# A change to a kernel

A Trainium2 kernel in raw Bass. Each change is traced through the code before it is run; then its result is given, and at the end why.

## The inputs

The reference program's inputs, by name, type and shape:

~~~text
L0_attn_hidden_states: float32 [4, 2048, 256]
L0_attn_in_proj_w: float32 [1024, 256]
L0_attn_conv_w: float32 [512, 4]
L0_attn_conv_b: float32 [512]
L0_attn_x_proj_w: float32 [96, 512]
L0_attn_dt_proj_w: float32 [512, 64]
L0_attn_dt_proj_b: float32 [512]
L0_attn_A_log: float32 [512, 16]
L0_attn_D_param: float32 [512]
L0_attn_out_proj_w: float32 [256, 512]
L0_ffn_w1_w: float32 [1024, 256]
L0_ffn_w1_s: float32 [1024]
L0_ffn_w2_w: float32 [1024, 256]
L0_ffn_w2_s: float32 [1024]
L0_ffn_h1_w: float32 [1024, 1024]
L0_ffn_h1_s: float32 [1024]
L0_ffn_h2_w: float32 [1024, 1024]
L0_ffn_h2_s: float32 [1024]
L0_ffn_w3_w: float32 [256, 1024]
L0_ffn_w3_s: float32 [256]
~~~

## The kernel

This version passes the check below. Parts that the changes do not touch are left out, as marked.

~~~python
import concourse.bass as bass
from concourse import mybir
from contextlib import ExitStack
import numpy as np
F32 = mybir.dt.float32
F32R = mybir.dt.float32r
BF16 = mybir.dt.bfloat16
I32 = mybir.dt.int32
ALU = mybir.AluOpType
ACT = mybir.ActivationFunctionType
P = 128
BATCH, SEQ, DM = 4, 2048, 256
DI, NS, DTR, TAPS = 512, 16, 64, 4
DH = 1024
NT = 512
TILES_B = SEQ // NT
TILES = BATCH * TILES_B
KM, KI, KH = DM // P, DI // P, DH // P
SUB = NT // P
GD, GN = 32, 4
QN = NS // GN
JC = P // GD
NK = KI * QN
# ... lines 24 to 30 stand in the diff
class Tile:
    def __init__(self, b, tt):
        self.b, self.tt = b, tt
    def count(self, per_tile, n):
        return self.b * (self.OF_STEP * per_tile) + (self.tt * per_tile + n)
# ... lines 36 to 45 left out
def exists(t):
    return t.number() is None or 0 <= t.number() < TILES
# ... lines 48 to 58 left out
DT_SLOTS = (24, 38, 54, 6)
Z_SLOTS = range(26, 26 + KI * KM)
ROWS_SLOTS = (42, 44, 46, 50, 54)
ROWS = len(ROWS_SLOTS)
X_SLOTS = (47, 48, 49, 49, 51, 52, 53, 53)
# ... lines 64 to 74 stand in the diff
    for back in range(1, len(places)):
        if places[(n - back) % len(places)] == places[n]:
            return n - back
def at_group(t, n):
    return (t, n) if n < NG else (t.following(), n - NG)
def dt_places(t, i, offset):
    for c in range(KI):
        if i == (DT_SLOTS[c] + offset) % NG:
            wraps = DT_SLOTS[c] + offset >= NG
            yield (t if c == KI - 1 or wraps else t.following()), c
def mamba_stage(nc, sems, xT, x, in_wT, conv_w, conv_b, xp_wT, dt_wT, dt_b, A_log, D_param, out_wT,
                fold, spread, ident, d_rows, du_rows, x1):
    ctx = ExitStack()
    with ctx:
        def sb(name, shape, dt=F32):
            return ctx.enter_context(nc.sbuf_tensor(name, shape, dt))
        def sem(name):
            return sems.enter_context(nc.semaphore(name))
        w_in = sb("w_in", [P, KM, 2 * DI])
        w_xp = sb("w_xp", [P, KI, DTR + 2 * NS])
# ... lines 95 to 100 stand in the diff
        taps = sb("taps", [P, KI, TAPS])
        cb = sb("cb", [P, KI])
        dtb = sb("dtb", [P, KI])
        dpar = sb("dpar", [P, KI])
        a_neg = sb("a_neg", [P, NG])
        zeros = sb("zeros", [P, KI * (TAPS - 1)])
        xT_sb = sb("xT_sb", [P, KM, NT])
        x_nat = sb("x_nat", [P, SUB, DM])
        res = sb("res", [P, SUB, DM])
        xb = sb("xb", [P, KI, TAPS - 1 + NT])
# ... lines 111 to 117 stand in the diff
        sp_r = [sb(f"sp_r{i}", [P, NT]) for i in range(2)]
        db = sb("db", [P, DBSTEPS, JC, NT])
        h = sb("h", [P, HSTEPS, JC, NT])
        hc = sb("hc", [P, HCSTEPS, JC, NT])
# ... lines 122 to 126 left out
        xd = sb("xd", [DTR, NT])
        bc = [sb(f"bc{i}", [P, NT], F32R) for i in range(2)]
        bank = [ctx.enter_context(nc.psum_tensor(f"bank{i}", [P, NT], F32)) for i in range(8)]
        p_mm, p_dt, p_b, p_y, decays = bank[0:2], bank[2], bank[3], bank[4], bank[5:8]
        weights_in = sem("weights_in")
        zeroed = sem("zeroed")
        a_exp = sem("a_exp")
        consts = sem("consts")
        xT_in, x_in, x1_out = sem("xT_in"), sem("x_in"), sem("x1_out")
        x_mm, z_mm, conv_mm, xd_mm, rows_mm, dt_mm, out_mm = (
            sem(s) for s in ("x_mm", "z_mm", "conv_mm", "xd_mm", "rows_mm", "dt_mm", "out_mm"))
        x_sb, z_sb, conv_sb, xd_sb, xd_lo, rows_sb, dt_sb, out_sb = (
            sem(s) for s in ("x_sb", "z_sb", "conv_sb", "xd_sb", "xd_lo", "rows_sb", "dt_sb", "out_sb"))
        halo, silu_u, silu_z = sem("halo"), sem("silu_u"), sem("silu_z")
        sp_act = sem("sp_act")
        sp_dve = sem("sp_dve")
        delta, du = sem("delta"), sem("du")
        d_in = [sem("d_in0"), sem("d_in1")]
        du_in = [sem("du_in0"), sem("du_in1")]
        d_out, du_out = ([sem(f"{s}_out{i}") for i in range(2)] for s in ("d", "du"))
        b_bc = sem("b_bc")
        decay = sem("decay")
        db_dve, db_pool = sem("db_dve"), sem("db_pool")
        scanned = sem("scanned")
# ... lines 151 to 161 stand in the diff
        @block.sync
        def _(sp):
            for dst, src in (
                (w_in[:], in_wT.rearrange("(k p) e -> p k e", p=P)),
                (w_xp[:], xp_wT.rearrange("(k p) e -> p k e", p=P)),
                (w_dt[:], dt_wT),
                (w_out[:], out_wT.rearrange("(k p) e -> p k e", p=P)),
# ... lines 169 to 171 left out
                (dpar[:], D_param),
                (a_neg[:], A_log),
                (fold_w[:], fold),
                (db[:, 0, 0:2, :].rearrange("p a t -> p (a t)")[DTR:P], spread),
                (db[:, 1, 0, 0:P], ident),
            ):
                sp.dma_start(dst, src).then_inc(weights_in, 16)
            def load_xT(t):
                sp.dma_start(xT_sb[:], xT[t.b, :, t.tt * NT:(t.tt + 1) * NT]
                             .rearrange("(k p) t -> p k t", p=P)).then_inc(xT_in, 16)
            def copies(t, c):
                k = c % 2
                sp.wait_ge(delta, t.count(KI, c + 1))
                sp.dma_start(d_rows[k], sp_r[k][:]).then_inc(d_out[k], 16)
                sp.wait_ge(du, t.count(KI, c + 1))
                sp.dma_start(du_rows[k], sp_w[k][:]).then_inc(du_out[k], 16)
                sp.wait_ge(decay, t.count(NG, GC * (c - 1) + DECAY0))
                sp.sem_inc(waited, 1)
                sp.wait_ge(d_out[k], t.count(32, 16 * (c // 2 + 1)))
                for nn in range(GN):
                    sp.dma_start(d_bc[k][nn * GD:(nn + 1) * GD, :, :],
# ... lines 193 to 199 stand in the diff
                    sp.dma_start(du_bc[k][nn * GD:(nn + 1) * GD, :, :],
                                 du_rows[k].rearrange("(j d) t -> d j t", d=GD)).then_inc(du_in[k], 16)
            def load_next(t):
                sp.wait_ge(x_mm, t.count(KI, KI))
                sp.sem_inc(waited, 1)
                sp.wait_ge(z_mm, t.count(KI, KI))
                sp.sem_inc(waited, 1)
# ... lines 207 to 212 left out
            def tile(t):
                nxt = t.following()
                rows = slice(t.tt * NT, (t.tt + 1) * NT)
                sp.wait_ge(out_sb, t.count(SUB, OUT0))
                sp.sem_inc(waited, 1)
                sp.dma_start(x_nat[:], x[t.b, rows, :].rearrange("(s p) c -> p s c", p=P)).then_inc(x_in, 16)
                copies(t, 3)
                if exists(nxt):
                    copies(nxt, 0)
                if exists(nxt.following()):
                    load_next(nxt)
                if exists(nxt):
                    copies(nxt, 1)
                    copies(nxt, 2)
                sp.wait_ge(ln_out, t.count(SUB, 2 * SUB))
                sp.sem_inc(waited, 1)
                sp.dma_start(x1[t.b, rows, :].rearrange("(s p) c -> p s c", p=P), res[:]).then_inc(x1_out, 16)
# ... lines 230 to 234 left out
            sp.wait_ge(x1_out, 16 * TILES + 16)
        @block.tensor
        def _(pe):
            pe.wait_ge(weights_in, 16 * WEIGHTS)
            pe.wait_ge(consts, 2)
            pe.sem_inc(folded, FOLDED0)
            def x_product(t, j, k):
# ... lines 242 to 248 left out
                last = pe.matmul(p_mm[X_BANK[j]][:], w_in[:, k, j * P:(j + 1) * P], xT_sb[:, k, :],
                                 start=k == 0, stop=k == KM - 1)
                if k == KM - 1:
                    last.then_inc(x_mm, 1)
            def z_product(t, j, k):
                if k == 0:
                    if j >= 2:
                        pe.wait_ge(z_sb, t.count(KI, j - 1))
                    elif j == 1:
                        pe.wait_ge(xd_sb, t.count(2, 2))
                        pe.wait_ge(xd_lo, t.count(1, 1))
                last = pe.matmul(p_mm[(1 + j) % 2][:], w_in[:, k, DI + j * P:DI + (j + 1) * P], xT_sb[:, k, :],
                                 start=k == 0, stop=k == KM - 1)
                if k == KM - 1:
                    last.then_inc(z_mm, 1)
            def conv_product(t, j, k):
                if k == 0:
# ... lines 266 to 269 left out
                    elif not is_first(t):
                        pe.wait_ge(out_sb, SeqTile(t.b, t.tt - 2).count(SUB, 3 + j + OUT0))
                last = pe.matmul(p_mm[j % 2][:], w_conv[:, j, k, :], xb[:, j, k:k + NT],
                                 start=k == 0, stop=k == TAPS - 1)
                if k == TAPS - 1:
                    last.then_inc(conv_mm, 1)
            def front(t, i):
                par = t.tt % 2
                if i in CONV_SLOTS:
                    conv_product(t, *divmod(i - CONV_SLOTS.start, TAPS))
                if i in XD_SLOTS:
                    k = i - XD_SLOTS.start
                    if k == 0:
                        pe.wait_ge(conv_sb, t.count(KI, KI))
                        pe.wait_ge(silu_u, t.count(1, 1))
                    last = pe.matmul(p_mm[0][0:DTR + 2 * NS, :], w_xp[:, k, :], uz[par][:, k, :],
                                     start=k == 0, stop=k == KI - 1)
                    if k == KI - 1:
                        last.then_inc(xd_mm, 1)
                if i in Z_SLOTS:
                    z_product(t, *divmod(Z_SLOTS.index(i), KM))
                if i in ROWS_SLOTS:
                    rows(t, ROWS_SLOTS.index(i))
# ... lines 293 to 300 stand in the diff
                    pe.wait_ge(xd_lo, t.count(1, 1))
                    pe.wait_ge(z_sb, t.count(KI, 3 + r))
                else:
                    pe.wait_ge(rows_sb, t.count(ROWS, 2 if r == 2 else r))
                    if r > 2 and exists(nxt):
                        pe.wait_ge(x_sb, nxt.count(KI, 1 if r == 3 else 3))
                spread_rows(p_mm[ROWS_BANK[r]], t, ROWS_OF[r], rows_mm)
            def spread_rows(dst, t, which, done):
                pe.matmul(dst[:], spread_w[:, which, :], bc[t.tt % 2][DTR:P, :], start=True, stop=True).then_inc(done, 1)
            def early(t, i):
                for use, slot in enumerate(X_SLOTS):
                    if i == slot:
                        x_product(t, *divmod(use, KM))
            def spread_b(t, k):
                c, q = divmod(k, QN)
# ... lines 316 to 333 stand in the diff
                        pe.wait_ge(out_sb, t.count(SUB, s - 1 + OUT0))
                    elif not exists(nxt):
                        pe.wait_ge(out_sb, t.count(SUB, OUT0))
                    elif s == 0 and exists(nxt.following()):
                        pe.wait_ge(x_sb, nxt.following().count(KI, KI))
                    else:
# ... lines 340 to 357 stand in the diff
                        front(nxt, i)
# ... lines 359 to 364 stand in the diff
                        if exists(t):
                            project(t, *part)
                    if n % JC == FOLD_AFTER % JC:
                        now, g = at_group(t, n - FOLD_AFTER)
                        if exists(now):
# ... lines 370 to 377 left out
        def _(act):
# ... lines 379 to 383 left out
            act.sem_inc(decay, DECAY0)
            def front(t, i):
                par = t.tt % 2
                for j in range(KI):
                    if i == Z_SLOTS[KM * j + KM - 1] + 1:
                        act.wait_ge(z_mm, t.count(KI, j + 1))
                        act.activation(uz[par][:, KI + j, :], p_mm[(1 + j) % 2][:], ACT.Copy).then_inc(z_sb, 1)
                    if i == CONV_SLOTS.start + TAPS * j + TAPS:
                        act.wait_ge(conv_mm, t.count(KI, j + 1))
                        act.activation(uz[par][:, j, :], p_mm[j % 2][:], ACT.Identity,
                                       bias=cb[:, j:j + 1]).then_inc(conv_sb, 1)
                if i == SILU_Z_SLOT:
                    act.wait_ge(z_sb, t.count(KI, KI))
                    act.activation(uz[par][:, KI:], uz[par][:, KI:], ACT.Silu).then_inc(silu_z, 1)
                    act.preload_act_table_set(EXP_LN)
                elif i == SILU_U_SLOT:
                    act.wait_ge(conv_sb, t.count(KI, KI))
                    act.activation(uz[par][:, 0:KI], uz[par][:, 0:KI], ACT.Silu).then_inc(silu_u, 1)
                    act.preload_act_table_set(EXP_LN)
                elif i == XD_SLOTS.stop:
                    act.wait_ge(xd_mm, t.count(1, 1))
                    act.activation(xd[:], p_mm[0][0:DTR, :], ACT.Copy).then_inc(xd_sb, 1)
                    act.activation(bc[par][DTR:DTR + 2 * NS, :], p_mm[0][DTR:DTR + 2 * NS, :],
                                   ACT.Copy).then_inc(xd_sb, 1)
                elif i - 1 in ROWS_SLOTS:
# ... lines 409 to 416 stand in the diff
                        dst = c_rows[:, q, :]
                    act.activation(dst, p_mm[ROWS_BANK[r]][:], ACT.Copy).then_inc(rows_sb, 1)
            def softplus(t, c, step):
                k, x_ps = c % 2, p_dt
                n = t.count(4 * KI, 4 * c)
                if step == 1:
                    act.wait_ge(dt_mm, t.count(KI, c + 1))
                    if not (is_first(t) and c == 0):
                        act.wait_ge(delta, t.count(KI, c))
                    act.activation(sp_e[:], x_ps[:], ACT.Abs, bias=dtb[:, c:c + 1]).then_inc(sp_act, 1)
                    act.wait_ge(sp_act, n + 1)
                    act.activation(sp_e[:], sp_e[:], ACT.Exp, scale=-1.0).then_inc(sp_act, 1)
                elif step == 2:
                    if not is_first(t) or c > 1:
                        act.wait_ge(d_in[k], t.count(2 * COPIES, COPIES * (c // 2)))
                        act.wait_ge(du, t.count(KI, c - 1))
                    act.activation(sp_r[k][:], x_ps[:], ACT.Relu, bias=dtb[:, c:c + 1]).then_inc(dt_sb, 1)
                    if not is_first(t) or c > 1:
                        act.wait_ge(du_in[k], t.count(2 * COPIES, COPIES * (c // 2)))
                    act.wait_ge(sp_act, n + 2)
                    act.activation(sp_w[k][:], sp_e[:], ACT.Identity, bias=1.0).then_inc(sp_act, 1)
# ... lines 438 to 443 stand in the diff
                        if not is_first(t):
                            act.wait_ge(conv_mm, SeqTile(t.b, -1).count(KI, KI))
                        act.activation(xb[:, :, 0:TAPS - 1],
                                       zeros[:].rearrange("p (k w) -> p k w", k=KI),
                                       ACT.Copy).then_inc(halo, 1)
                    else:
                        act.wait_ge(conv_mm, SeqTile(t.b, t.tt - 1).count(KI, KI))
                        act.wait_ge(x_sb, SeqTile(t.b, t.tt - 1).count(KI, KI))
                        act.activation(xb[:, :, 0:TAPS - 1], xb[:, :, NT:NT + TAPS - 1],
                                       ACT.Copy).then_inc(halo, 1)
                for j in range(KI):
                    if i == X_SLOTS[KM * j + KM - 1] + 1:
                        act.wait_ge(halo, t.count(1, 1))
                        act.wait_ge(x_mm, t.count(KI, j + 1))
                        act.activation(xb[:, j, TAPS - 1:], p_mm[X_BANK[j]][:], ACT.Copy).then_inc(x_sb, 1)
            def decay_of(t, g):
                c, j = g // GC, g % JC
                if g % GC == 0:
                    act.wait_ge(d_in[c % 2], t.count(2 * COPIES, COPIES * (c // 2 + 1)))
                act.wait_ge(scanned, t.count(NG, holder_before(DECAY_BANK, g) + 1 + SCANNED0))
                act.activation(decays[DECAY_BANK[g]][:], d_bc[c % 2][:, j, :], ACT.Exp,
                               scale=a_neg[:, g:g + 1]).then_inc(decay, 1)
            def save(t, k):
                act.wait_ge(scanned, t.count(NG, JC * (k + 1) + SCANNED0))
                src = (zeros[:, 0:JC] if t.tt == TILES_B - 1 else
                       h[:, H_SLOT[k], :, NT - 1:NT].rearrange("p a b -> p (a b)"))
                act.activation(state[:, JC * k:JC * (k + 1)], src, ACT.Copy).then_inc(saved, 1)
            def norm(t, i):
# ... lines 472 to 477 left out
                elif i == 11:
                    act.wait_ge(ln_pool, t.count(N_NEWTON, N_NEWTON))
                    for s in range(SUB):
                        act.activation(res[:, s, :], res[:, s, :], ACT.Identity, scale=y4[:, s:s + 1],
                                       bias=nb4[:, s:s + 1]).then_inc(ln_out, 1)
            for i in range(X_SLOTS[0], X_SLOTS[-1] + 2):
                early(OPENING, i)
            def tile(t):
                nxt = t.following()
                for i in range(NG):
                    n = OFF + i
                    now, g = at_group(t, n + EXP_LEAD)
                    if exists(now):
                        decay_of(now, g)
                    if n % JC == 1:
                        now, g = at_group(t, n - 1 - JC)
                        if exists(now):
                            save(now, g // JC)
                    if exists(t):
                        norm(t, i)
                    if exists(nxt):
                        front(nxt, i)
                    for step in (1, 2, 3):
# ... lines 501 to 508 stand in the diff
                    tile(SeqTile(b, tt))
            for t in LAST_ROW:
                tile(t)
            for i in (7, 11):
                norm(PAST, i)
        @block.gpsimd
        def _(pool):
            pool.memset(zeros[:], 0.0).then_inc(zeroed, 1)
            pool.sem_inc(hc_done, HC0)
            pool.sem_inc(db_pool, POOL0)
            def times_c(t, k):
                q = k % QN
                pool.wait_ge(scanned, t.count(NG, JC * (k + 1) + SCANNED0))
                if k < QN:
                    pool.wait_ge(rows_sb, t.count(ROWS, q + 2 if q else 1))
                pool.wait_ge(folded, t.count(NK, k - HCSTEPS + 1 + FOLDED0))
# ... lines 525 to 552 stand in the diff
                    pool.sem_inc(waited, 1)
                var = mv[:, :, 1:2].rearrange("p a b -> p (a b)")
                mean = mv[:, :, 0:1].rearrange("p a b -> p (a b)")
                pool.wait_ge(ln_act, t.count(2, 2))
                pool.sem_inc(waited, 1)
                pool.tensor_scalar(var4[:], var, EPS, 1.0, ALU.add, ALU.mult).then_inc(ln_pool, 1)
                pool.tensor_tensor(a4[:], y4[:], y4[:], ALU.mult).then_inc(ln_pool, 1)
                done(2)
                pool.tensor_tensor(a4[:], a4[:], var4[:], ALU.mult).then_inc(ln_pool, 1)
                done(3)
                pool.tensor_scalar(a4[:], a4[:], -0.5, 1.5, ALU.mult, ALU.add).then_inc(ln_pool, 1)
                done(4)
                pool.tensor_tensor(y4[:], y4[:], a4[:], ALU.mult).then_inc(ln_pool, 1)
                done(5)
                pool.tensor_tensor(nb4[:], mean, y4[:], ALU.mult).then_inc(ln_pool, 1)
                done(6)
                pool.tensor_scalar(nb4[:], nb4[:], -1.0, 0.0, ALU.mult, ALU.add).then_inc(ln_pool, 1)
            def tile(t):
                nxt = t.following()
                for i in range(NG):
# ... lines 573 to 593 stand in the diff
                    tile(SeqTile(b, tt))
            for t in LAST_ROW:
                tile(t)
            norm(PAST)
        @block.vector
        def _(dve):
            dve.wait_ge(weights_in, 16 * WEIGHTS)
            ident_sb = db[:, 1, 0, 0:P]
            dve.tensor_copy(spread_w, db[:, 0, 0:2, :].rearrange("p a (g m) -> p (a g) m", m=P)[DTR:P])
# ... lines 603 to 608 stand in the diff
            dve.tensor_scalar(a_neg[:], a_neg[:], -1.0, None, ALU.mult).then_inc(consts, 1)
            dve.memset(res[:], 0.0).then_inc(out_sb, OUT0)
# ... lines 611 to 617 stand in the diff
                dve.wait_ge(b_bc, t.count(KI * QV, QV * c + q + 1))
# ... lines 619 to 626 stand in the diff
                dve.wait_ge(decay, t.count(NG, g + 1 + DECAY0))
                if j == 0:
# ... lines 629 to 638 stand in the diff
                k = c % 2
                if step == 4:
                    dve.wait_ge(sp_act, t.count(4 * KI, 4 * c + 4))
                    dve.scalar_tensor_tensor(out=p_dt[:], in0=sp_w[k][:], scalar=-1.0, in1=p_dt[:],
                                             op0=ALU.add, op1=ALU.subtract).then_inc(sp_dve, 1)
                elif step == 5:
                    dve.wait_ge(sp_dve, t.count(2 * KI, 2 * c + 1))
                    dve.scalar_tensor_tensor(out=sp_e[:], in0=p_dt[:], scalar=0.0, in1=sp_e[:],
                                             op0=ALU.max, op1=ALU.subtract).then_inc(sp_dve, 1)
            def low_rows(t):
                rows = bc[t.tt % 2]
# ... lines 650 to 665 stand in the diff
                    s = i - STATS_SLOT
                    if s == 0:
                        dve.wait_ge(out_sb, t.count(SUB, OUT0))
                    dve.bn_stats(stats[:, s, :], res[:, s, :]).then_inc(ln_dve, 1)
                elif i == AGGR_SLOT:
                    dve.wait_ge(ln_dve, t.count(2 * SUB, SUB))
                    dve.sem_inc(waited, 1)
                    for s in range(SUB):
                        dve.bn_aggr(mv[:, s, :], stats[:, s, :]).then_inc(ln_dve, 1)
            def tile(t):
                nxt = t.following()
                for i in range(NG):
                    n = OFF + i
                    if exists(t):
                        norm(t, i)
                    now, g = at_group(t, n)
                    if exists(now):
                        scan(now, g)
                    if n % JC == 0:
                        now, g = at_group(t, n + JC)
                        if exists(now) and g // JC % QN < QV:
                            times_b(now, g // JC)
                    for step in (4, 5):
                        for now, c in dt_places(t, i, step):
                            if exists(now):
# ... lines 691 to 705 stand in the diff
                    tile(SeqTile(b, tt))
            for t in LAST_ROW:
                tile(t)
            for i in range(AGGR_SLOT + 1):
                norm(PAST, i)
N_RSTD = 3 + 4 * 4
def rstd_step(dve, n, var4, y4, a4):
    if n == 0:
        return dve.tensor_scalar(var4[:], var4[:], EPS, None, ALU.add)
    if n == 1:
        return dve.tensor_scalar(a4[:].bitcast(I32), var4[:].bitcast(I32), 1, None, ALU.logical_shift_right)
    if n == 2:
        return dve.tensor_scalar(y4[:].bitcast(I32), a4[:].bitcast(I32), -1.0, RSQRT_SEED, ALU.mult, ALU.add)
    if n % 4 == 3:
        return dve.tensor_tensor(a4[:], y4[:], y4[:], ALU.mult)
    if n % 4 == 0:
        return dve.tensor_tensor(a4[:], a4[:], var4[:], ALU.mult)
    if n % 4 == 1:
        return dve.tensor_scalar(a4[:], a4[:], -0.5, 1.5, ALU.mult, ALU.add)
    return dve.tensor_tensor(y4[:], y4[:], a4[:], ALU.mult)
W_COLS = (2 * KM + 2 * KH) * DH + KH * DM
W1_AT, W2_AT, H1_AT, H2_AT, W3_AT = 0, KM * DH, 2 * KM * DH, (2 * KM + KH) * DH, (2 * KM + 2 * KH) * DH
def ffn_stage(nc, sems, ctx, split, branch, weights, x1, scales, s3, ident, out):
# ... lines 729 to 731 left out
    def sb(name, shape, dt=F32):
        return ctx.enter_context(nc.sbuf_tensor(tag + name, shape, dt))
    def sem(name):
        return sems.enter_context(nc.semaphore(tag + name))
    x_nat = [sb(f"x_nat{i}", [P, SUB, DM]) for i in range(2)]
    x_t = [[sb(f"x_t{i}{j}", [P, KM, NT], WT) for j in range(parts)] for i in range(2)]
    acts = [[sb(f"act{i}{j}", [P, KH, NT], WT) for j in range(parts)] for i in range(2)]
    hring = [sb(f"h{i}", [P, NT]) for i in range(3)] if split else None
    silu_t = [sb(f"silu{i}", [P, NT]) for i in range(2)]
    res = sb("res", [P, SUB, DM])
    sc = sb("sc", [P, 4, KH])
    s3b = sb("s3b", [P, DM])
# ... lines 744 to 747 left out
    bank = [ctx.enter_context(nc.psum_tensor(f"{tag}bank{i}", [P, NT], F32)) for i in range(8)]
    p_w1, p_w2, p_h, p_o = bank[0:2], bank[2:4], bank[4:6], bank[6:8]
    consts_in, stored = sem("consts_in"), sem("stored")
    x_in = [sem("x_in0"), sem("x_in1")]
    tr_mm, w1_mm, w2_mm, h_mm, o_mm = (sem(s) for s in ("tr_mm", "w1_mm", "w2_mm", "h_mm", "o_mm"))
    xt_hi, xt_lo = sem("xt_hi"), sem("xt_lo")
    silu, gate, gelu = sem("silu"), sem("gate"), sem("gelu")
    hi, lo = sem("hi"), sem("lo")
    scaled, summed = sem("scaled"), sem("summed")
    ln_dve, ln_out = sem("ln_dve"), sem("ln_out")
    waited = sem("waited")
# ... lines 759 to 761 left out
    def exists(t):
        return not isinstance(t.b, int) or t.b < STEPS
# ... lines 764 to 766 left out
    def _(sp):
        def body():
# ... lines 769 to 772 left out
            def load(t):
                row = t.b * (2 * NT) + t.tt * NT
                sp.dma_start(x_nat[t.tt][:], x1[bass.ds(row, NT), :].rearrange("(s p) c -> p s c", p=P))\
                  .then_inc(x_in[t.tt], 16)
            def tile(t):
                if exists(t.following()):
                    sp.wait_ge(summed, t.count(SUB, SUB))
                    sp.sem_inc(waited, 1)
                    load(t.following())
                sp.wait_ge(ln_out, t.count(SUB, SUB))
                sp.sem_inc(waited, 1)
                sp.dma_start(out[bass.ds(t.b * (2 * NT) + t.tt * NT, NT), :]
                             .rearrange("(s p) c -> p s c", p=P), res[:]).then_inc(stored, 16)
# ... lines 786 to 794 left out
    def _(pe):
        def body():
            pe.wait_ge(consts_in, 16 * 6)
            def product(dst, n_k, w_at, ins, rows_w, cols, wait=None):
                for k in range(n_k):
                    if wait:
                        wait(k)
                    for j in range(parts):
                        last = pe.matmul(dst, weights[:, w_at + k * rows_w + cols:w_at + k * rows_w + cols + P],
                                         ins[j][:, k, :], start=k == 0 and j == 0,
                                         stop=k == n_k - 1 and j == parts - 1)
                return last
            def transposes(t):
                pe.wait_ge(x_in[t.tt], t.b * 16 + 16)
                for k in range(KM):
                    if t is not first:
                        pe.wait_ge(scaled, PairTile(t.b, t.tt - 1).count(SUB, SUB))
                    for s in range(SUB):
                        last = pe.transpose(p_o[k][:, s * P:(s + 1) * P], x_nat[t.tt][:, s, k * P:(k + 1) * P],
                                            idn[:])
                    last.then_inc(tr_mm, 1)
            def gated(t):
                pe.wait_ge(xt_lo if split else xt_hi, t.count(KM, KM))
                for m in range(KH):
                    pe.wait_ge(silu, t.count(KH, m + 1))
                    product(p_w1[m % 2][:], KM, W1_AT, x_t[t.tt], DH, m * P).then_inc(w1_mm, 1)
                    pe.wait_ge(gate, t.count(KH, m + 1))
                    product(p_w2[m % 2][:], KM, W2_AT, x_t[t.tt], DH, m * P).then_inc(w2_mm, 1)
            def hidden(t, layer):
                w_at = (H1_AT, H2_AT)[layer]
                done = lo if split else (gate, gelu)[layer]
                def arrived(k):
                    if split:
                        pe.wait_ge(lo, t.count(L3, layer * KH + k + 1))
                    elif layer == 0:
                        pe.wait_ge(gate, t.count(KH, k + 1 + 2))
# ... lines 831 to 838 left out
            def output(t):
                for s in range(SUB):
# ... lines 841 to 845 left out
                    for k in range(KH):
# ... lines 847 to 851 left out
                        for j in range(parts):
                            last = pe.matmul(p_o[s % 2][:, 0:DM], acts[0][j][:, k, s * P:(s + 1) * P],
                                             weights[:, W3_AT + k * DM:W3_AT + (k + 1) * DM],
                                             start=k == 0 and j == 0, stop=k == KH - 1 and j == parts - 1)
                    last.then_inc(o_mm, 1)
# ... lines 857 to 871 left out
    def _(act):
        def body():
            act.wait_ge(consts_in, 16 * 6)
            act.sem_inc(silu, 2)
            act.sem_inc(gelu, 2)
            def transposed(t):
                for k in range(KM):
                    act.wait_ge(tr_mm, t.count(KM, k + 1))
                    act.activation(x_t[t.tt][0][:, k, :], p_o[k][:], ACT.Copy).then_inc(xt_hi, 1)
            def high(t, c):
                if c < KH:
                    act.wait_ge(gate, t.count(KH, c + 1 + 2))
                else:
                    act.wait_ge(gelu, t.count(2 * KH, c - KH + 1 + 2))
                act.activation(acts[(c // KH) % 2][0][:, c % KH, :], hring[c % 3][:], ACT.Copy).then_inc(hi, 1)
            def gated(t):
                for m in range(KH):
                    act.wait_ge(w1_mm, t.count(KH, m + 1))
                    if m > 1 or t is not first:
                        act.wait_ge(gate, t.count(KH, m - 2 + 1 + 2))
# ... lines 892 to 897 left out
            def hidden(t, layer):
                for m in range(KH):
                    c = (layer + 1) * KH + m
                    act.wait_ge(h_mm, t.count(2 * KH, layer * KH + m + 1))
                    if split:
                        act.wait_ge(lo, t.count(L3, c - 2))
                        dst = hring[c % 3][:]
                    else:
                        dst = acts[1 - layer][0][:, m, :]
# ... lines 907 to 926 left out
    def _(dve):
        def body():
            dve.wait_ge(consts_in, 16 * 6)
            dve.sem_inc(gate, 2)
            dve.sem_inc(scaled, 4)
            dve.sem_inc(summed, 4)
            dve.sem_inc(stored, 16)
            def transposed(t):
                if split:
                    for k in range(KM):
                        dve.wait_ge(xt_hi, t.count(KM, k + 1))
                        dve.tensor_tensor(x_t[t.tt][1][:, k, :], p_o[k][:], x_t[t.tt][0][:, k, :].bitcast(F32),
                                          ALU.subtract).then_inc(xt_lo, 1)
            def low(t, c):
                a = acts[(c // KH) % 2]
                dve.wait_ge(hi, t.count(L3, c + 1))
                dve.tensor_tensor(a[1][:, c % KH, :], hring[c % 3][:], a[0][:, c % KH, :].bitcast(F32),
                                  ALU.subtract).then_inc(lo, 1)
            def gated(t):
                for m in range(KH):
# ... lines 947 to 950 left out
                    dst = hring[m % 3][:] if split else acts[0][0][:, m, :]
                    dve.scalar_tensor_tensor(out=dst, in0=p_w2[m % 2][:], scalar=sc[:, 1, m:m + 1],
                                             in1=silu_t[m % 2][:], op0=ALU.mult, op1=ALU.mult).then_inc(gate, 1)
# ... lines 954 to 963 left out
            def residual(t):
                for s in range(SUB):
                    dve.wait_ge(o_mm, t.count(SUB, s + 1))
                    if s == 0:
                        dve.wait_ge(stored, t.count(16, 16))
                    dve.tensor_tensor(res[:, s, :], p_o[s % 2][:, 0:DM], s3b[:], ALU.mult).then_inc(scaled, 1)
                    dve.wait_ge(scaled, t.count(SUB, s + 1 + 4))
                    dve.tensor_tensor(res[:, s, :], res[:, s, :], x_nat[t.tt][:, s, :], ALU.add).then_inc(summed, 1)
# ... lines 972 to 1012 left out
def round_weights(nc, sems, ctx, a, flag):
# ... lines 1014 to 1017 left out
    weights = ctx.enter_context(nc.sbuf_tensor("weights_r", [P, W_COLS], F32R))
    with ExitStack() as own:
        stage = [own.enter_context(nc.sbuf_tensor(f"stage{i}", [P, DH], F32)) for i in range(ring)]
        lost = [own.enter_context(nc.sbuf_tensor(f"lost{i}", [P, DH], BF16)) for i in range(2)]
        ones = own.enter_context(nc.sbuf_tensor("ones", [P, P], BF16))
        losses = own.enter_context(nc.sbuf_tensor("losses", [P, 1], F32))
        total = own.enter_context(nc.psum_tensor("total", [P, NT], F32))
        loaded = [sems.enter_context(nc.semaphore(f"w_loaded{i}")) for i in range(ring)]
        ones_set, rounded, took, counted, summed, checked = (
            sems.enter_context(nc.semaphore(s)) for s in
            ("ones_set", "w_rounded", "w_took", "w_counted", "w_summed", "w_checked"))
        with nc.Block() as block:
# ... lines 1030 to 1058 left out
            def _(pe):
                pe.wait_ge(ones_set, 1)
                for i in range(n):
                    pe.wait_ge(took, i + 1)
                    first_col = 0
                    while first_col < cols[i]:
                        width = min(NT, cols[i] - first_col)
                        last = pe.matmul(total[:, 0:width], ones[:], lost[i % 2][:, first_col:first_col + width],
# ... lines 1067 to 1071 left out
def load_float32_weights(nc, sems, ctx, a, branch):
    weights = ctx.enter_context(nc.sbuf_tensor("weights_f32", [P, W_COLS], F32))
# ... lines 1074 to 1144 left out
~~~

## The check

Each version is built for the chip and then run in the instruction-level simulator with its race detector on. The run must end, and the outputs must be finite and agree with the reference within bounds. A version can fail by a data race, a semaphore race, a deadlock, NaN or inf, wrong values, a read of memory that it has not written, or a refusal by the build. The simulator fills memory that was never written with NaN and refuses most reads of bytes that still belong to an earlier tile.

## Change 1, to the kernel above

~~~diff
--- before.py
+++ after.py
@@ -24,7 +24,7 @@
 NG = NK * JC
 GC = QN * JC
 HSTEPS, DBSTEPS, HCSTEPS = 3, 2, 2
-QV = QN - 1
+QV, JV = QN - 1, 2
 EPS = 1e-5
 EXP_LN = "natural_log_exp_and_others"
 RSQRT_SEED = float(0x5F3759DF)
@@ -64,11 +64,12 @@
 ROWS_OF = (QN, QV, QN + 1, QN + 2, QN + 3)
 ROWS_BANK, X_BANK = (1, 0, 1, 0, 1), (0, 1, 1, 0)
 FOLD_AFTER = 10
-SKIP_AFTER, GATE_AFTER = GC - JC + FOLD_AFTER + 1, GC - JC + FOLD_AFTER + 3
+GATE_AFTER = GC - JC + FOLD_AFTER + 2
 SILU_Z_SLOT = 40
 OUT_SLOTS = {55: ((0, 0, 2),), 56: ((1, 0, 2),), 57: ((0, 3, 3), (1, 3, 3)), 59: ((2, 0, 3),), 60: ((3, 0, 3),)}
 SUM_SLOTS = (58, 59, 61, 62)
 EXP_LEAD = 2
+COPY_B_AFTER = 3
 DECAY_BANK = [g % 3 if g < NG - 1 else 1 for g in range(NG)]
 H_SLOT = [k % HSTEPS if k < NK - 1 else 1 for k in range(NK)]
 def holder_before(places, n):
@@ -95,6 +96,8 @@
         w_out = sb("w_out", [P, KI, DM])
         w_conv = sb("w_conv", [P, KI, TAPS, P])
         fold_w = sb("fold_w", [P, GD])
+        w_skip = sb("w_skip", [P, KI, P])
+        w_id = sb("w_id", [P, 2, P])
         w_dt = sb("w_dt", [DTR, DI])
         w_spread = sb("w_spread", [P, 2 * QN, P], F32R)
         spread_w = w_spread[DTR:P]
@@ -111,7 +114,7 @@
         uz = [sb(f"uz{i}", [P, 2 * KI, NT]) for i in range(2)]
         d_bc = [sb(f"d_bc{i}", [P, JC, NT]) for i in range(2)]
         du_bc = [sb(f"du_bc{i}", [P, JC, NT]) for i in range(2)]
-        b_row = sb("b_row", [P, NT])
+        b_row = sb("b_row", [P, 2, NT])
         c_rows = sb("c_rows", [P, QN, NT])
         sp_e = sb("sp_e", [P, NT])
         sp_w = [sb(f"sp_w{i}", [P, NT]) for i in range(2)]
@@ -151,11 +154,13 @@
         saved = sem("saved")
         hc_done = sem("hc_done")
         folded = sem("folded")
-        y_sb, gated = sem("y_sb"), sem("gated")
+        gated = sem("gated")
+        b_sb = sem("b_sb")
+        dx_mm = sem("dx_mm")
         ln_dve, ln_act, ln_pool, ln_out = sem("ln_dve"), sem("ln_act"), sem("ln_pool"), sem("ln_out")
         waited = sem("waited")
         N_NEWTON = 7
-        DECAY0, SCANNED0, SAVED0, HC0, FOLDED0, DVE0, POOL0, OUT0 = 2 * GC, 2 * JC, NK, QN, HCSTEPS, 2 * QV, 2, SUB + 1
+        DECAY0, SCANNED0, SAVED0, HC0, FOLDED0, DVE0, POOL0, OUT0, GATED0 = 2 * GC, 2 * JC, NK, QN, HCSTEPS, 2 * QV, 4, SUB + 1, 1
         COPIES = 16 * GN
         block = ctx.enter_context(nc.Block())
         WEIGHTS = 12
@@ -193,7 +198,7 @@
                                  d_rows[k].rearrange("(j d) t -> d j t", d=GD)).then_inc(d_in[k], 16)
                 sp.wait_ge(db_dve, t.count(KI * QV, QV * (c - 1) + DVE0))
                 sp.sem_inc(waited, 1)
-                sp.wait_ge(db_pool, t.count(KI, c - 1 + POOL0))
+                sp.wait_ge(db_pool, t.count(2 * KI, 2 * (c - 1) + POOL0))
                 sp.sem_inc(waited, 1)
                 sp.wait_ge(du_out[k], t.count(32, 16 * (c // 2 + 1)))
                 for nn in range(GN):
@@ -293,8 +298,13 @@
             def step_sizes(t, c):
                 pe.wait_ge(xd_sb, t.count(2, 2))
                 if not (is_first(t) and c == 0):
-                    pe.wait_ge(sp_dve, t.count(2 * KI, 2 * c))
+                    pe.wait_ge(delta, t.count(KI, c))
                 pe.matmul(p_dt[:], w_dt[:, c * P:(c + 1) * P], xd[:], start=True, stop=True).then_inc(dt_mm, 1)
+            def step_sum(t, c):
+                pe.wait_ge(dt_sb, t.count(KI, c + 1))
+                pe.wait_ge(sp_dve, t.count(2 * KI, 2 * c + 2))
+                pe.matmul(p_dt[:], w_id[:, 0, :], sp_r[c % 2][:], start=True, stop=False)
+                pe.matmul(p_dt[:], w_id[:, 1, :], sp_e[:], start=False, stop=True).then_inc(dx_mm, 1)
             def rows(t, r):
                 nxt = t.following()
                 if r < 2:
@@ -316,18 +326,21 @@
                 if k == 0:
                     pe.wait_ge(xd_lo, t.count(1, 1))
                 pe.wait_ge(db_dve, t.count(KI * QV, QV * c + q + DVE0))
+                if k == QN:
+                    pe.wait_ge(b_sb, t.count(1, 1))
                 spread_rows(p_b, t, q, b_bc)
             def fold_step(t, k):
                 c, q = divmod(k, QN)
                 if q == 0:
-                    pe.wait_ge(y_sb, t.count(KI, c + 1))
+                    pe.wait_ge(gated, t.count(KI, c + GATED0))
+                    pe.matmul(p_y[:], w_skip[:, c, :], uz[t.tt % 2][:, c, :], start=True, stop=False)
                 pe.wait_ge(hc_done, t.count(NK, k + 1 + HC0))
                 for j in range(JC):
                     last = pe.matmul(p_y[GD * j:GD * j + GD, :], fold_w[:], hc[:, k % HCSTEPS, j, :],
-                                     start=q == 0, stop=q == QN - 1, tile_position=(0, GD * j))
+                                     start=False, stop=q == QN - 1, tile_position=(0, GD * j))
                 last.then_inc(folded, 1)
             def project(t, s, k_first, k_last):
-                pe.wait_ge(gated, t.count(KI, k_last + 1))
+                pe.wait_ge(gated, t.count(KI, k_last + 1 + GATED0))
                 if k_first == 0:
                     nxt = t.following()
                     if s >= 2:
@@ -340,18 +353,20 @@
                         pe.wait_ge(rows_sb, nxt.count(ROWS, ROWS - 1 + s))
                 zs = uz[t.tt % 2]
                 for k in range(k_first, k_last + 1):
-                    last = pe.matmul(p_mm[s % 2][:, 0:DM], zs[:, KI + k, s * P:(s + 1) * P],
-                                     w_out[:, k, :], start=k == 0, stop=k == KI - 1)
+                    pe.matmul(p_mm[s % 2][:, 0:DM], zs[:, KI + k, s * P:(s + 1) * P],
+                              w_out[:, k, :], start=k == 0, stop=False)
                 if k_last == KI - 1:
-                    last.then_inc(out_mm, 1)
+                    pe.wait_ge(x_in, t.count(16, 16))
+                    pe.matmul(p_mm[s % 2][:, 0:DM], w_id[:, 0, :], x_nat[:, s, :],
+                              start=False, stop=True).then_inc(out_mm, 1)
             for i in range(X_SLOTS[0], X_SLOTS[-1] + 1):
                 early(OPENING, i)
             def tile(t):
                 nxt = t.following()
                 for i in range(NG):
                     n = OFF + i
-                    if n % JC == 1:
-                        now, g = at_group(t, n - 1 + 2 * JC)
+                    if n % JC == 2:
+                        now, g = at_group(t, n - 2 + 2 * JC)
                         if exists(now) and g // JC % QN < QV:
                             spread_b(now, g // JC)
                     if exists(nxt):
@@ -359,6 +374,9 @@
                     for now, c in dt_places(t, i, 0):
                         if exists(now):
                             step_sizes(now, c)
+                    for now, c in dt_places(t, i, 6):
+                        if exists(now):
+                            step_sum(now, c)
                     if exists(nxt.following()):
                         early(nxt.following(), i)
                     for part in OUT_SLOTS.get(i, ()):
@@ -409,8 +427,8 @@
                     r = ROWS_SLOTS.index(i - 1)
                     act.wait_ge(rows_mm, t.count(ROWS, r + 1))
                     if r == 1:
-                        act.wait_ge(db_pool, t.count(KI, POOL0))
-                        dst = b_row[:]
+                        act.wait_ge(db_pool, t.count(2 * KI, POOL0))
+                        dst = b_row[:, 1, :]
                     else:
                         q = ROWS_OF[r] - QN
                         act.wait_ge(hc_done, t.count(NK, q - QN + 1 + HC0))
@@ -438,6 +456,19 @@
                 elif step == 3:
                     act.wait_ge(dt_sb, t.count(KI, c + 1))
                     act.activation(x_ps[:], sp_e[:], ACT.Ln, bias=1.0).then_inc(sp_act, 1)
+            def step_size(t, c):
+                act.wait_ge(dx_mm, t.count(KI, c + 1))
+                act.activation(sp_r[c % 2][:], p_dt[:], ACT.Copy).then_inc(delta, 1)
+            def copy_b(t):
+                act.wait_ge(b_bc, t.count(KI * QV, QV))
+                act.wait_ge(db_pool, t.count(2 * KI, POOL0 - 1))
+                act.activation(b_row[:, 0, :], p_b[:], ACT.Copy).then_inc(b_sb, 1)
+            def total(t, s):
+                if s == 0:
+                    act.wait_ge(ln_out, t.count(SUB, SUB))
+                    act.wait_ge(x1_out, t.count(16, 16))
+                act.wait_ge(out_mm, t.count(SUB, s + 1))
+                act.activation(res[:, s, :], p_mm[s % 2][:, 0:DM], ACT.Copy).then_inc(out_sb, 1)
             def early(t, i):
                 if i == X_SLOTS[0]:
                     if t.tt == 0:
@@ -501,8 +532,16 @@
                         for now, c in dt_places(t, i, step):
                             if exists(now):
                                 softplus(now, c, step)
+                    for now, c in dt_places(t, i, 7):
+                        if exists(now):
+                            step_size(now, c)
+                    now, g = at_group(t, n - COPY_B_AFTER)
+                    if g == 0 and exists(now):
+                        copy_b(now)
                     if exists(nxt.following()):
                         early(nxt.following(), i)
+                    if i in SUM_SLOTS and exists(t):
+                        total(t, SUM_SLOTS.index(i))
             tile(BEFORE)
             with act.Fori(0, BATCH - 1) as b:
                 for tt in range(TILES_B):
@@ -525,28 +564,22 @@
                 pool.tensor_tensor(hc[:, k % HCSTEPS], h[:, H_SLOT[k]],
                                    c_rows[:, q, :].unsqueeze(1).broadcast_to([P, JC, NT]), ALU.mult).then_inc(hc_done, 1)
             def times_b(t, k):
-                c = k // QN
+                c, q = divmod(k, QN)
                 pool.wait_ge(du_in[c % 2], t.count(2 * COPIES, COPIES * (c // 2 + 1)))
-                if c == 0:
+                if c == 0 and q == QV:
                     pool.wait_ge(rows_sb, t.count(ROWS, 2))
+                elif c == 0:
+                    pool.wait_ge(b_sb, t.count(1, 1))
                 pool.wait_ge(scanned, t.count(NG, JC * (k - DBSTEPS + 1) + SCANNED0))
-                pool.tensor_tensor(db[:, k % DBSTEPS], du_bc[c % 2][:],
-                                   b_row[:].unsqueeze(1).broadcast_to([P, JC, NT]), ALU.mult).then_inc(db_pool, 1)
-            def softplus(t, c, step):
+                j = 0 if q == QV else JV
+                pool.tensor_tensor(db[:, k % DBSTEPS, j:], du_bc[c % 2][:, j:],
+                                   b_row[:, q - QV + 1, :].unsqueeze(1).broadcast_to([P, JC - j, NT]),
+                                   ALU.mult).then_inc(db_pool, 1)
+            def softplus(t, c):
                 k = c % 2
-                if step == 6:
-                    pool.wait_ge(sp_dve, t.count(2 * KI, 2 * c + 2))
-                    pool.wait_ge(dt_sb, t.count(KI, c + 1))
-                    pool.tensor_tensor(sp_r[k][:], sp_r[k][:], sp_e[:], ALU.subtract).then_inc(delta, 1)
-                elif step == 7:
-                    pool.wait_ge(delta, t.count(KI, c + 1))
-                    pool.wait_ge(silu_u, t.count(1, 1))
-                    pool.tensor_tensor(sp_w[k][:], sp_r[k][:], uz[t.tt % 2][:, c, :], ALU.mult).then_inc(du, 1)
-            def gate(t, c):
-                pool.wait_ge(y_sb, t.count(KI, c + 1 + 1))
-                pool.wait_ge(silu_z, t.count(1, 1))
-                zs = uz[t.tt % 2]
-                pool.tensor_tensor(zs[:, KI + c, :], zs[:, c, :], zs[:, KI + c, :], ALU.mult).then_inc(gated, 1)
+                pool.wait_ge(delta, t.count(KI, c + 1))
+                pool.wait_ge(silu_u, t.count(1, 1))
+                pool.tensor_tensor(sp_w[k][:], sp_r[k][:], uz[t.tt % 2][:, c, :], ALU.mult).then_inc(du, 1)
             def norm(t):
                 def done(n):
                     pool.wait_ge(ln_pool, t.count(N_NEWTON, n))
@@ -573,21 +606,16 @@
                     n = OFF + i
                     if n % JC == 0:
                         now, g = at_group(t, n + JC)
-                        if exists(now) and g // JC % QN == QV:
+                        if exists(now) and g // JC % QN >= QV - 1:
                             times_b(now, g // JC)
                         now, g = at_group(t, n - JC)
                         if exists(now):
                             times_c(now, g // JC)
-                    for step in (6, 7):
-                        for now, c in dt_places(t, i, step):
-                            if exists(now):
-                                softplus(now, c, step)
+                    for now, c in dt_places(t, i, 8):
+                        if exists(now):
+                            softplus(now, c)
                     if i == 8 and exists(t):
                         norm(t)
-                    if n % GC == GATE_AFTER % GC:
-                        now, g = at_group(t, n - GATE_AFTER)
-                        if exists(now):
-                            gate(now, g // GC)
             tile(BEFORE)
             with pool.Fori(0, BATCH - 1) as b:
                 for tt in range(TILES_B):
@@ -603,6 +631,10 @@
             for j in range(KI):
                 for k in range(TAPS):
                     last = dve.tensor_scalar(w_conv[:, j, k, :], ident_sb, taps[:, j, k:k + 1], None, ALU.mult)
+            for c in range(KI):
+                dve.tensor_scalar(w_skip[:, c, :], ident_sb, dpar[:, c:c + 1], None, ALU.mult)
+            dve.tensor_copy(w_id[:, 0, :], ident_sb)
+            last = dve.tensor_scalar(w_id[:, 1, :], ident_sb, -1.0, None, ALU.mult)
             last.then_inc(consts, 1)
             dve.memset(eps_col[:], EPS)
             dve.wait_ge(a_exp, 1)
@@ -611,7 +643,7 @@
             dve.memset(state[:], 0.0).then_inc(saved, SAVED0)
             dve.sem_inc(scanned, SCANNED0)
             dve.sem_inc(db_dve, DVE0)
-            dve.sem_inc(y_sb, 1)
+            dve.sem_inc(gated, GATED0)
             dve.sem_inc(x1_out, 16)
             def times_b(t, k):
                 c, q = divmod(k, QN)
@@ -619,8 +651,9 @@
                 if q == 0:
                     dve.wait_ge(du_in[c % 2], t.count(2 * COPIES, COPIES * (c // 2 + 1)))
                 dve.wait_ge(scanned, t.count(NG, JC * (k - DBSTEPS + 1) + SCANNED0))
-                dve.tensor_tensor(db[:, k % DBSTEPS], p_b[:].unsqueeze(1).broadcast_to([P, JC, NT]),
-                                  du_bc[c % 2][:], ALU.mult).then_inc(db_dve, 1)
+                j = JV if q == QV - 1 else JC
+                dve.tensor_tensor(db[:, k % DBSTEPS, 0:j], p_b[:].unsqueeze(1).broadcast_to([P, j, NT]),
+                                  du_bc[c % 2][:, 0:j], ALU.mult).then_inc(db_dve, 1)
             def scan(t, g):
                 k, j = divmod(g, JC)
                 c, q = divmod(k, QN)
@@ -629,10 +662,12 @@
                     if q < QV:
                         dve.wait_ge(db_dve, t.count(KI * QV, QV * c + q + 1 + DVE0))
                     else:
-                        dve.wait_ge(db_pool, t.count(KI, c + 1 + POOL0))
+                        dve.wait_ge(db_pool, t.count(2 * KI, 2 * c + 2 + POOL0))
                     before = holder_before(H_SLOT, k)
                     dve.wait_ge(saved, t.count(NK, before + 1 + SAVED0))
                     dve.wait_ge(hc_done, t.count(NK, before + 1 + HC0))
+                elif j == JV and q == QV - 1:
+                    dve.wait_ge(db_pool, t.count(2 * KI, 2 * c + 1 + POOL0))
                 dve.tensor_tensor_scan(h[:, H_SLOT[k], j, :], decays[DECAY_BANK[g]][:], db[:, k % DBSTEPS, j, :],
                                        state[:, g:g + 1], ALU.mult, ALU.add).then_inc(scanned, 1)
             def softplus(t, c, step):
@@ -650,16 +685,11 @@
                 dve.wait_ge(xd_sb, t.count(2, 2))
                 dve.tensor_tensor(rows[DTR + 2 * NS:P, :], p_mm[0][DTR:DTR + 2 * NS, :],
                                   rows[DTR:DTR + 2 * NS, :].bitcast(F32), ALU.subtract).then_inc(xd_lo, 1)
-            def skip(t, c):
-                u = uz[t.tt % 2][:, c, :]
+            def gate(t, c):
+                zs = uz[t.tt % 2]
                 dve.wait_ge(folded, t.count(NK, QN * (c + 1) + FOLDED0))
-                dve.scalar_tensor_tensor(out=u, in0=u, scalar=dpar[:, c:c + 1], in1=p_y[:],
-                                         op0=ALU.mult, op1=ALU.add).then_inc(y_sb, 1)
-            def residual(t, s):
-                dve.wait_ge(out_mm, t.count(SUB, s + 1))
-                if s == 0:
-                    dve.wait_ge(x_in, t.count(16, 16))
-                dve.tensor_tensor(res[:, s, :], p_mm[s % 2][:, 0:DM], x_nat[:, s, :], ALU.add).then_inc(out_sb, 1)
+                dve.wait_ge(silu_z, t.count(1, 1))
+                dve.tensor_tensor(zs[:, KI + c, :], p_y[:], zs[:, KI + c, :], ALU.mult).then_inc(gated, 1)
             STATS_SLOT, AGGR_SLOT = 1, 5
             def norm(t, i):
                 if STATS_SLOT <= i < STATS_SLOT + SUB:
@@ -691,15 +721,10 @@
                                 softplus(now, c, step)
                     if i == XD_SLOTS.stop + 1 and exists(nxt):
                         low_rows(nxt)
-                    if n % GC == SKIP_AFTER % GC:
-                        now, g = at_group(t, n - SKIP_AFTER)
+                    if n % GC == GATE_AFTER % GC:
+                        now, g = at_group(t, n - GATE_AFTER)
                         if exists(now):
-                            skip(now, g // GC)
-                    if i in SUM_SLOTS and exists(t):
-                        if i == SUM_SLOTS[0]:
-                            dve.wait_ge(ln_out, t.count(SUB, SUB))
-                            dve.wait_ge(x1_out, t.count(16, 16))
-                        residual(t, SUM_SLOTS.index(i))
+                            gate(now, g // GC)
             tile(BEFORE)
             with dve.Fori(0, BATCH - 1) as b:
                 for tt in range(TILES_B):
~~~

### Trace

1. The diff in order.
 - Constants: `JV = 2`; `GATE_AFTER` = 16-4+10+2 = 24; `COPY_B_AFTER = 3`. QN=4, JC=4, NK=16, NG=64, GC=16, QV=3.
 - SBUF: `w_skip` (2 KiB), `w_id` (1 KiB), `b_row` doubled (+2 KiB).
 - Semaphores: `y_sb` goes; `b_sb` and `dx_mm` come; `POOL0` 4, `GATED0` 1.
 - Sync: `du_bc` reuse waits with two `db_pool` counts per chunk.
 - Tensor: `step_sum` into `p_dt`; the skip product opens the `p_y` group; `x_nat` joins `project`; `spread_b` moves one slot later.
 - Scalar: `step_size`, `copy_b` (reads `p_b`), `total` (writes `res`).
 - Pool: half of q=2 and all of q=3 of `db`; the subtraction and gate leave.
 - Vector: builds the weights, takes `gate`, does half of `times_b` for q=2, loses `skip` and `residual`.

2. Space and constants. The printed tensors come to about 199 KiB per partition with the 5 KiB added, against 208 usable. Lines 122 to 126 are left out, but no overflow shows. `w_skip` and `w_id` are written from `ident_sb`, `dpar` before the `last.then_inc(consts, 1)` of the final instruction; PE waits `consts` 2. These are defined before use.

3. `p_y`. Is the accumulation sound? `w_skip` with `start=True` writes 128 partitions by 512 columns, so it clears and sets bits in all four quadrants. The folds with `start=False` then add per column tile, as the Trainium skill's PSUM page describes. Reuse: `gated` >= 4t+c+1 means c gates of this tile plus the preset, so chunk c-1 has been read. First trip: 1 from `dve.sem_inc(gated, GATED0)`. Middle, t=3, c=2: 15 = 1+12+2. `project` with `k_last`=3 waits 4t+5, which is all four gates. Closed.

4. Lifetime of u. It is no longer changed in place, and PE reads it after `silu_u` was waited for in `front`. Its next writer, two tiles on, follows `conv_mm` on the same PE queue, where matmuls complete in order. Pool's read precedes `du` and hence the scans of the same tile. Closed.

5. Softplus. `step_sum` waits `dt_sb` c+1 and `sp_dve` 2c+2, so Relu's `sp_r` and the final `sp_e` are there and Vector has finished with `p_dt`. The result is `sp_r - sp_e`, the old formula. Scalar waits `dx_mm`, copies into `sp_r`, increments `delta`. The next `step_sizes` waits `delta` c before overwriting `p_dt`, and step 1 of the next chunk waits the same before overwriting `sp_e`. Slots for c=0: 24 (PE), 25, 26, 27 (Scalar), 28, 29 (Vector), 30 (PE), 31 (Scalar), 32 (Pool). For c=2: 54 to 62, no wrap. Each wait looks back to a lower slot. Closed.

6. `db_pool`. Preset 4, eight per tile. Sync for chunk c waits 8t+2(c-1)+4: both products of chunk c-2 are done. Scan with q=2, j=2 waits 2c+1+4; q=3, j=0 waits 2c+2+4. The tile-last values are 8t+11 and 8t+12; both are reached. `b_row[:, 1]` is rewritten after 8t+4, every earlier product; `b_row[:, 0]` after 8t+3, which is the seventh product of the previous tile, its last q=2. Index `q - QV + 1` gives 0 and 1. Closed.

7. Does splitting `db` leave a hole? For k=2 Vector writes 0:2 and Pool 2:4 of slot 0; both wait `scanned` 4+8, after groups 0 to 3 have used the slot. Scan 8 waits `db_dve`, which covers scan 9 behind it on Vector's queue; scan 10 waits `db_pool`. Pool's operands are SBUF only, as it must have no PSUM operand. Closed.

8. Projection and `res`. PE waits `x_in` 16t+16 before reading `x_nat`; Sync reloads only after `out_sb` 4t+5, which follows `out_mm` of the earlier tile. Output 2 at slot 59 needs `total` 0 at slot 58; output 3 at slot 60 needs `total` 1 at 59. No cycle. `out_sb` has its preset from Vector and later counts from Scalar, but the first `total` follows `out_mm`, `gated` and so Vector's earlier memset, so the order is fixed. `x1_out` 16 in the first tile can only be the preset, since the first store needs `ln_out` 8, later on Scalar's queue. Closed.

9. `p_b`, which now has two readers. Does the next write wait for both? `spread_b` waits all earlier `db_dve` counts, and at `k == QN` also `b_sb`. The write side is ordered.

10. Are the two readers ordered with each other? For t=0, PE spreads k=2 at n=2 and raises `b_bc` to 3. Scalar's `copy_b` at n=3 waits `b_bc` >= 3 and `db_pool` >= 3, the latter preset. Vector's `times_b(k=2)` at n=4 waits `b_bc` >= 3 and `scanned` 12, its own counts. `du_in` is waited for only at q=0. Line 618 stands between the printed lines and is unchanged, so it cannot name the new `b_sb`.
 Could another chain order them? Before `times_b(2)` Vector has run `scan(4)`, which waits decay 4, issued by Scalar at n=2, before `copy_b`. Decay 5 is also issued before the copy; decay 6, after it, is waited for only by `scan(6)`, later than `times_b(2)`. In the other direction, `copy_b` waits nothing that `times_b(2)` increments: it does not wait `db_dve`, and the decay 5 before it waits only for the scan of group 2. So no edge runs either way.

11. What does that amount to? Both accesses are reads, so the bytes agree. Yet the Trainium skill's PSUM page says that a ScalarE read with a VectorE read of one bank and quadrant collides, reads against reads included, and that the hardware does not arbitrate. Both take all 128 partitions of bank 3. In time, the copy follows decay 5, which may start once scan 2 ends, so it lands about scan 4; `times_b(2)` follows scan 4 directly. The two can touch, once per tile. Whether the detector counts two reads as a bank conflict is not stated.

12. Neighbouring bank users show no second case: `p_dt` is handed over by `sp_act`, `sp_dve`, `dx_mm`, `delta`; `p_y` is read by Vector alone; the `p_mm` outputs by Scalar alone, except that `low_rows` also reads `p_mm[0]`. `low_rows` waits `xd_sb` 2 after Scalar's reads of its bank.

13. Weighing. Counts, lifetimes, accumulation and slot order close. One place stays open: the unordered Scalar and Vector reads of `p_b` for c=0, q=2, met in the first tile. It is possible rather than certain, because it depends on reads being judged as conflicting and on overlap. The likeliest failure is a PSUM bank conflict there; otherwise the version should pass.

Verdict before the run: it fails with a data race (chance of passing: 45 in 100).

### Result

The version failed with a data race.

~~~text
PsumBankConflict: PSUM bank conflict (core 0): DVE READ(bank3) and the earlier Activation READ(bank3) both use PSUM bank 3, partitions 0-31, and nothing orders them: the earlier instruction is Activation instruction #40 and engine DVE is only synchronized with Activation instructions through #37.
Prior Instruction I-3440 : ACT Activation wait:S[db_pool]>=3 out=[dt.float32@b_row_set:[[1024, 128], [1, 512]]] in=[dt.float32@bank3_set:[[512, 128], [1, 512]], 0, 1, 0] func=ActivationFunctionType.Copy  update:S[b_sb]++1
Current Instruction I-7982 : DVE TensorTensor wait:S[scanned]>=12 out=[dt.float32@db_set:[[4096, 128], [1, 1024]]] in=[dt.float32@bank3_set:[[512, 128], [0, 2], [1, 512]], dt.float32@du_bc0_set:[[2048, 128], [1, 1024]]] op=AluOpType.mult  update:S[db_dve]++1
~~~

## Trying a fix

Steps 10 and 11 found this fault. `DVE READ(bank3)` is Vector's `times_b(t, 2)` with `scanned >= 12`. The earlier Activation instruction #40 is `copy_b`, while DVE is synchronized only through #37. The repair must order these two reads of `p_b`; a wait on `b_sb` in Vector's `times_b` supplies that.

~~~diff
--- before.py
+++ after.py
@@ -652,4 +652,6 @@
                     dve.wait_ge(du_in[c % 2], t.count(2 * COPIES, COPIES * (c // 2 + 1)))
                 dve.wait_ge(scanned, t.count(NG, JC * (k - DBSTEPS + 1) + SCANNED0))
+                if k == QV - 1:
+                    dve.wait_ge(b_sb, t.count(1, 1))
                 j = JV if q == QV - 1 else JC
                 dve.tensor_tensor(db[:, k % DBSTEPS, 0:j], p_b[:].unsqueeze(1).broadcast_to([P, j, NT]),
~~~

Vector reads `p_b` for k=2 only after the tile's `copy_b` has raised `b_sb`, so the two readers are ordered in every tile. `copy_b` stands at group slot 3; it needs `b_bc` from slot 2 and Pool products of the previous tile, while Vector waits at slot 4, so no cycle shows. Space and counts stay unchanged. The remaining risk is a later fault hidden by this first message, perhaps a bank or semaphore race in left-out lines. Chance of passing: 82 in 100.

The patched version passed the check.

The pass confirms that the wait orders the two reads of bank 3 and that no second fault that the check can find lay behind them, though the patched version was not run on a chip. The patch cures the fault. It gives up any overlap of Vector's k=2 product with the tile's `copy_b`, and holds that product until Scalar has worked through its queue to the copy. Products for other k gain no wait.

## Why change 1 failed

The rule comes from the Trainium skill's PSUM page: two engines that access one bank and quadrant need ordering between them, reads included. An edge from each reader to the next write does not give it. Before the change Vector alone read `p_b`, so there was no pair of readers to order.

On a chip overlapping reads raise `PSUM_COLLISION` and mostly return wrong data, so harm is possible; how often the two overlap is not run.

The trace in hindsight. The verdict before the run was right. Steps 9 to 11 decided it: step 10's "no edge runs either way" holds, and it names the pair that the check refused.

Step 13 is false in "possible rather than certain, because it depends on reads being judged as conflicting and on overlap": reads do count, and the message objects because "nothing orders them", with no overlap named.

The result settles step 11's doubt, "Whether the detector counts two reads as a bank conflict is not stated". That the copy "lands about scan 4" is a timing guess, not run. Step 2's space conclusion rested on left-out lines; the patched version carries the same buffers and builds.

To carry over. When a change gives a PSUM bank a second reader on another engine, look for a semaphore edge, or a chain of them, between the two readers, not only from each reader to the next write: on trn2 a ScalarE read and a VectorE read of one bank and quadrant collide when they overlap in time.
